# A change to a kernel

A Trainium2 kernel in raw Bass. Each change is traced through the code before it is run; then its result is given, and at the end why.

## The inputs

From the reference program:

~~~python
kernel_name = 'mk_gnn_resnorm_d2_gnn_r32_e8f6f0'
~~~

The reference program's inputs, by name, type and shape:

~~~text
x: float32 [512, 256]
src: int32 [16384]
dst: int32 [16384]
edge_attr_512: float32 [16384, 512]
L0_gnn_m0_w: float32 [512, 256]
L0_gnn_m0_b: float32 [256]
L0_gnn_m1_w: float32 [256, 256]
L0_gnn_m1_b: float32 [256]
L0_gnn_m2_w: float32 [256, 256]
L0_gnn_m2_b: float32 [256]
L0_gnn_d0_w: float32 [256, 1024]
L0_gnn_d0_b: float32 [1024]
L0_gnn_d1_w: float32 [1024, 1024]
L0_gnn_d1_b: float32 [1024]
L0_gnn_d2_w: float32 [1024, 256]
L0_gnn_d2_b: float32 [256]
L0_gnn_ln1_g: float32 [256]
L0_gnn_ln1_b: float32 [256]
L0_gnn_ln2_g: float32 [256]
L0_gnn_ln2_b: float32 [256]
L1_gnn_Wq: float32 [256, 256]
L1_gnn_Wk: float32 [256, 256]
L1_gnn_Wv: float32 [256, 256]
L1_gnn_O_w: float32 [256, 256]
L1_gnn_O_b: float32 [256]
L1_gnn_ln1_w: float32 [256]
L1_gnn_ln1_b: float32 [256]
L1_gnn_f1_w: float32 [256, 512]
L1_gnn_f1_b: float32 [512]
L1_gnn_f2_w: float32 [512, 256]
L1_gnn_f2_b: float32 [256]
L1_gnn_ln2_w: float32 [256]
L1_gnn_ln2_b: float32 [256]
L1_gnn_gru_w_ih: float32 [256, 768]
L1_gnn_gru_w_hh: float32 [256, 768]
L1_gnn_gru_b_ih: float32 [768]
L1_gnn_gru_b_hh: float32 [768]
~~~

## The kernel

This version passes the check below. Parts that the changes do not touch are left out, as marked.

~~~python
from contextlib import ExitStack
import concourse.bass as bass
from concourse import mybir
F32 = mybir.dt.float32
F32R = mybir.dt.float32r
BF16 = mybir.dt.bfloat16
FP16 = mybir.dt.float16
I32 = mybir.dt.int32
ALU = mybir.AluOpType
ACT = mybir.ActivationFunctionType
AX_X = mybir.AxisListType.X
P = 128
N = 512
H = 256
E = 16384
EIN = 512
D = 1024
HEADS = 8
DH = H // HEADS
BLK = 512
TB = BLK // P
NBLK = E // BLK
KE = EIN // P
KH = H // P
KD = D // P
NC = N // P
LN_EPS = 1e-5
PACK_BITS = 12
DIRECT = (NBLK - 2, NBLK - 1)
SORT_BLOCKS = (4,) * 6 + (3,) * 2
SORTS = len(SORT_BLOCKS)
SORT_FIRST = tuple(sum(SORT_BLOCKS[:s]) for s in range(SORTS))
COLS_SORT = max(SORT_BLOCKS) * TB
TILES = COLS_SORT + NC - 1
CHUNK = 5
SORT_TILES = tuple(n * TB + NC - 1 for n in SORT_BLOCKS)
CHUNKS = [(s, c, min(CHUNK, SORT_TILES[s] - c * CHUNK)) for s in range(SORTS) for c in range(-(-SORT_TILES[s] // CHUNK))]
NQ = len(CHUNKS)
COUNT_AFTER = (6, 13, 20, 26)
COUNTS = len(COUNT_AFTER) + 1
ROW = H + 3
RSQRT_SEED = 0x5F3759DF - (1 << 22)
COLS = {}
# ... lines 44 to 48 left out
NCOLS = _at
ROWS = {}
# ... lines 51 to 56 left out
NROWS = _at
def gnn_kernel(nc, x_rows_d, edges_d, src_d, dst_d, w0_d, w1_d, w2_d, m2b_d, cols_d, rows_d, d0_d, d1_d, d2_d,
               wqk_d, wv_d, wo_d, f1_d, f2_d, wih_d, whh_d, out_d):
    ctx = ExitStack()
    with ctx:
        mem = [ctx]
        def sb(name, shape, dt=F32):
            return mem[0].enter_context(nc.sbuf_tensor(name, shape, dt))
        def sem(name):
            return ctx.enter_context(nc.semaphore(name))
# ... lines 67 to 84 left out
        group_row = sb("group_row", [P, NC, SORTS])
        tile_no = sb("tile_no", [P, SORTS, TB, CHUNK])
        tile_past = sb("tile_past", [P, 3, SORTS, TB, CHUNK])
        rank = sb("rank", [P, NC, SORTS, COLS_SORT])
        place_f = sb("place_f", [P, SORTS * COLS_SORT])
# ... lines 90 to 96 left out
        mem[0] = w_hi_mem
        w_hi = sb("w_hi", [P, (KE + 2 * KH) * H], F32R)
        w_hi_mem.close()
        mem[0] = edge_mem
        w_hi_free = sb("w_hi_free", [P, (KE + 2 * KH) * H], I32)
        w_lo = sb("w_lo", [P, (KE + 2 * KH) * H], F32R)
        m2b = sb("m2b", [P, H])
        x_raw_mem = ExitStack()
# ... lines 105 to 110 left out
        x_lo = sb("x_lo", [P, 2, KE, BLK], F32R)
        m_out = sb("m_out", [P, KH, BLK])
        m0_hi = sb("m0_hi", [P, KH, BLK], F32R)
        m0_lo = sb("m0_lo", [P, KH, BLK], F32R)
        m1_hi = sb("m1_hi", [P, KH, BLK], F32R)
        m1_lo = sb("m1_lo", [P, KH, BLK], F32R)
        m2_in = sb("m2_in", [P, 2, 2 * H])
        m2 = sb("m2", [P, 2, TB, ROW])
        sorted_raw = sb("sorted_raw", [P, 2, CHUNK, ROW])
        sorted_hi = sb("sorted_hi", [P, 2, CHUNK, H], F32R)
# ... lines 121 to 126 left out
        no_weight = sb("no_weight", [P, P], FP16)
        tile_group = sb("tile_group", [P, SORTS, TB, CHUNK], I32)
        place = sb("place", [P, SORTS * COLS_SORT], I32)
        direct_src = sb("direct_src", [P, len(DIRECT) * TB])
        packed, packed_last = (w_raw[:, at:at + 2 * N].bitcast(I32).rearrange("p (r n) -> p r n", r=2) for at in (0, 2 * N))
        def flat(x, par):
            return x[:, par].rearrange("p k e -> p (k e)")
        HALF_X = KE * BLK // 2
# ... lines 135 to 137 left out
        direct_lo = [flat(x_free, 0)[:, HALF_X:], flat(x_hi, 1)[:, HALF_X:]]
        direct_hot = [x.rearrange("p (t n) -> p t n", t=TB) for x in direct_hot]
        direct_pack, direct_hi, direct_lo = ([x.rearrange("p (t n) -> p t n", t=TB) for x in xs]
                                             for xs in (direct_pack, direct_hi, direct_lo))
        part, part_late = w_raw[:, 2 * N:3 * N].bitcast(I32), w_hi_free[:, 0:N]
        edge_mem.close()
        node_mem = ExitStack()
# ... lines 145 to 204 left out
        ps = ctx.enter_context(nc.psum_tensor("ps", [P, 8, 512], F32))
        SUM, CNT = 4, 6
        group_sum = ps[:, SUM:SUM + 2].rearrange("p b (h f) -> p (b h) f", h=2)
        group_cnt = ps[:, CNT:CNT + 2].rearrange("p b (h n) -> p (b h) n", h=2)
        sorted_d = nc.dram_tensor("sorted_rows", (SORTS * TILES * P, ROW), F32, kind="Internal").ap()
        SCORE_BANK, OUT_BANK = (2, 6, 2), (0, 1, 3)
        D0_BANK = (4, 6, 7, 5)
        GRU_BANKS = (0, 4, 6, 0)
        NODE_HALF = (range(0, NC // 2), range(NC // 2, NC))
        NH = N // 2
        HALF = (slice(0, NH), slice(NH, N))
        def col(name, i):
            at, _ = COLS[name]
            return cols[:, at + i:at + i + 1]
        def span(name):
            at, size = ROWS[name]
            return at, at + size
        def row(name, lo=0, n=None):
            at, size = ROWS[name]
            return rows[:, at + lo:at + lo + (n or size)]
        def product_rows(c):
            return ps[:, 4 + c, 0:H]
        def sum_rows(c):
            return group_sum[:, c]
        def turned_bank(half, k):
            return ps[:, 2 + half, k * NH:(k + 1) * NH]
        def row_half(r):
            return r.rearrange("p (a f) -> p a f", a=1).to_broadcast([P, NC // 2, H])
        def bias_row(i):
            return bias_sum[:, i]
        def row_all(name):
            return row(name).rearrange("p (a f) -> p a f", a=1).to_broadcast([P, NC, H])
        x_loaded = [sem("x_loaded0"), sem("x_loaded1")]
        x0_loaded = [sem("x0_loaded0"), sem("x0_loaded1")]
        w_loaded = [sem(f"w_loaded{g}") for g in range(4)]
        m2b_loaded, idx_loaded = sem("m2b_loaded"), sem("idx_loaded")
        cols_loaded, early_loaded, rows_loaded = sem("cols_loaded"), sem("early_loaded"), sem("rows_loaded")
        d2_loaded, second_loaded = sem("d2_loaded"), sem("second_loaded")
        consts = sem("consts")
        ident_zero, ident_ready = sem("ident_zero"), sem("ident_ready")
        w_hi_done, w_split = sem("w_hi_done"), sem("w_split")
        idx_step, group_ready, ranked, placed = sem("idx_step"), sem("group_ready"), sem("ranked"), sem("placed")
        x_hi_done, x_lo_done = sem("x_hi_done"), sem("x_lo_done")
        l0_done, l1_done, l2_done = sem("l0_done"), sem("l1_done"), sem("l2_done")
        gelu0, gelu1, gelu2 = sem("gelu0"), sem("gelu1"), sem("gelu2")
        lo0_done, lo1_done = sem("lo0_done"), sem("lo1_done")
        m2_biased, ids_in = sem("m2_biased"), sem("ids_in")
        filled = [sem(f"filled{s}") for s in range(SORTS)]
        scattered = [sem("scattered0"), sem("scattered1")]
        reloaded = [sem("reloaded0"), sem("reloaded1")]
        sorted_hi_done, sorted_ready, sorted_summed = sem("sorted_hi_done"), sem("sorted_ready"), sem("sorted_summed")
        direct_split, direct_hot_done, direct_summed = sem("direct_split"), sem("direct_hot_done"), sem("direct_summed")
        count_out, count_step = sem("count_out"), sem("count_step")
        hat_ready, hat_turned, act_ready = sem("hat_ready"), sem("hat_turned"), sem("act_ready")
        skip_ready = sem("skip_ready")
        d0_done, d1_done, d2_done = sem("d0_done"), sem("d1_done"), sem("d2_done")
        gelu_out, gelu_split = sem("gelu_out"), sem("gelu_split")
        d1w_hi_done, d1w_split = sem("d1w_hi_done"), sem("d1w_split")
        d2w_hi_done, d2w_split = sem("d2w_hi_done"), sem("d2w_split")
        qkv_done, qkv_out = sem("qkv_done"), sem("qkv_out")
        scores_ready, exp_done = sem("scores_ready"), sem("exp_done")
        prod_ready, prod_summed = sem("prod_ready"), sem("prod_summed")
        x1_out, x1_ready, gathered = sem("x1_out"), sem("x1_ready"), sem("gathered")
        rz_weights = sem("rz_weights")
        wqk_ready = sem("wqk_ready")
        bias_sums, b_hi_done, b_split = sem("bias_sums"), sem("b_hi_done"), sem("b_split")
        o_done, f1_done, f1_relu, f2_done = sem("o_done"), sem("f1_done"), sem("f1_relu"), sem("f2_done")
        gru_done, rz_sig = sem("gru_done"), sem("rz_sig")
        cand_ready, cand_tanh = sem("cand_ready"), sem("cand_tanh")
        out_ready, out_stored = sem("out_ready"), sem("out_stored")
        dve_step = sem("dve_step")
        W = [slice(g * KH * H, (g + 1) * KH * H) for g in range(4)]
        K_HALF = (slice(0, KE // 2), slice(KE // 2, KE))
        block = ctx.enter_context(nc.Block())
        def wait(eng, s, value):
            if not isinstance(value, int) or value > 0:
                eng.wait_ge(s, value)
        LAG_PREP, LAG_SUM = 5, 6
        COUNTS_OUT_AT = tuple(q + LAG_SUM + 1 for q in COUNT_AFTER[:-1])
        def bank_x(b):
            return 2 + b % 2
        def bank_y(b):
            return 3 - b % 2
        def last_of_sort(q):
            return q + 1 == NQ or CHUNKS[q + 1][0] != CHUNKS[q][0]
        def place_of(b, t):
            sort = max(s for s in range(SORTS) if SORT_FIRST[s] <= b)
            return sort * COLS_SORT + (b - SORT_FIRST[sort]) * TB + t
        @block.sync
        def _(sp):
            def load_x(b):
                wait(sp, x_lo_done, 2 * (b - 1))
                sp.dma_start(x_raw[:, b % 2].rearrange("p k e -> p (k e)"), edges_d[b]).then_inc(x_loaded[b % 2], 16)
            def fill(s):
                rows_s = sorted_d[s * TILES * P:(s * TILES + SORT_TILES[s]) * P].rearrange("(t p) f -> p t f", p=P)
                all_rows = no_edge[:].rearrange("p (a f) -> p a f", a=1).to_broadcast([P, SORT_TILES[s], ROW])
                sp.dma_start(rows_s, all_rows).then_inc(filled[s], 16)
            def reload(q):
                sort, c, n = CHUNKS[q]
                if c == 0:
                    past = SORT_FIRST[sort] + SORT_BLOCKS[sort]
                    for par in range(2):
                        sp.wait_ge(scattered[par], 64 * ((past + 1 - par) // 2))
                if q >= 2:
                    sp.wait_ge(sorted_ready, q - 1)
                at = (sort * TILES + CHUNK * c) * P
                sp.dma_start(sorted_raw[:, q % 2, 0:n], sorted_d[at:at + n * P].rearrange("(t p) f -> p t f", p=P)
                             ).then_inc(reloaded[q % 2], 16)
            for g, (ws, ks) in enumerate(zip(W[:2], K_HALF)):
                sp.dma_start(w_raw[:, ws], w0_d[:, ws]).then_inc(w_loaded[g], 16)
                sp.dma_start(x_raw[:, 0, ks].rearrange("p k e -> p (k e)"),
# ... lines 316 to 322 left out
            for b in range(NBLK):
                if b + 3 < NBLK:
                    load_x(b + 3)
                if b % 4 == 1 and b // 4 + 1 < SORTS:
                    fill(b // 4 + 1)
                if b == NBLK - 6:
# ... lines 329 to 348 left out
        SECOND = 16 * 7
        @block.gpsimd
        def _(pool):
# ... lines 352 to 359 left out
                               pattern=[[1, P]], channel_multiplier=-1)
            pool.affine_select(out=ident[:], in_=ident[:], compare_op=ALU.not_equal, fill=1.0, base=0,
                               pattern=[[-1, P]], channel_multiplier=1).then_inc(ident_ready, 1)
            pool.iota(sort_row[:], [[TILES * P, SORTS]], base=0, channel_multiplier=0,
                      allow_small_or_imprecise_dtypes=True)
            pool.iota(tile_no[:], [[0, SORTS], [CHUNK, TB], [1, CHUNK]], base=0, channel_multiplier=0,
                      allow_small_or_imprecise_dtypes=True).then_inc(consts, 1)
            pool.memset(count[:], 0.0).then_inc(count_step, 1)
            for b in range(DIRECT[0]):
                if b >= 2:
                    pool.wait_ge(scattered[b % 2], 64 * (b // 2))
                if b == 0:
                    pool.wait_ge(placed, 1)
                pool.tensor_copy(m2[:, b % 2, :, H:ROW], edge_id[:, b * TB:(b + 1) * TB]).then_inc(ids_in, 1)
                if b in SORT_FIRST:
                    pool.wait_ge(filled[SORT_FIRST.index(b)], 16)
                pool.wait_ge(ids_in, b + 1)
                for t in range(TB):
                    pool.wait_ge(gelu2, 2 * b + t // 2 + 1)
                    at = place_of(b, t)
                    pool.indirect_dma_start(out=sorted_d, out_offset=bass.IndirectOffsetOnAxis(ap=place[:, at:at + 1], axis=0),
                                            in_=m2[:, b % 2, t], in_offset=None).then_inc(scattered[b % 2], 16)
            pool.wait_ge(rows_loaded, 16)
            for i, (norm_bias, bias) in enumerate((("ln1_b", "d2_b"), ("t_ln1_b", "f2_b"))):
                pool.tensor_tensor(bias_sum[:, i], row(norm_bias), row(bias), ALU.add).then_inc(bias_sums, 2)
            pool.wait_ge(second_loaded, SECOND)
            pool.tensor_tensor(w_rz[:], w_ih[:, :, 0:2 * H], w_hh[:, :, 0:2 * H], ALU.add).then_inc(rz_weights, 1)
            one = slice(0, 1)
            ih, hh = rows[one, slice(*span("b_ih"))], rows[one, slice(*span("b_hh"))]
            pool.tensor_tensor(b_gru[one, 0:2 * H], ih[:, 0:2 * H], hh[:, 0:2 * H], ALU.add).then_inc(bias_sums, 1)
            pool.tensor_copy(b_gru[one, 2 * H:3 * H], ih[:, 2 * H:3 * H]).then_inc(bias_sums, 1)
            pool.tensor_copy(b_gru[one, 3 * H:4 * H], hh[:, 2 * H:3 * H]).then_inc(bias_sums, 1)
        @block.scalar
        def _(act):
            act.dma_start(src_i[:], src_d).then_inc(idx_loaded, 16)
            act.dma_start(dst_i[:], dst_d).then_inc(idx_loaded, 16)
            act.dma_start(cols[:], cols_d).then_inc(cols_loaded, 16)
            act.dma_start(m2b[:], m2b_d[:, 0:H].to_broadcast([P, H])).then_inc(m2b_loaded, 16)
            def round_x(b):
                for h in range(2):
                    if h == 0:
                        act.wait_ge(x_loaded[b % 2], 16 * ((b + 1) // 2))
                        wait(act, l0_done, 2 * (b - 1))
                    nc.scalar.activation(x_hi[:, b % 2, K_HALF[h]], x_raw[:, b % 2, K_HALF[h]],
                                         ACT.Copy).then_inc(x_hi_done, 1)
            def gelu(done, out_hi, bank, bias, signal, b, m):
                act.wait_ge(done, 2 * b + m + 1)
                nc.scalar.activation(m_out[:, m], ps[:, bank], ACT.Gelu, bias=col(bias, m))
                nc.scalar.activation(out_hi[:, m], ps[:, bank], ACT.Gelu, bias=col(bias, m)).then_inc(signal, 1)
            def gelu_0(b, m):
                wait(act, lo1_done, 2 * (b - 1) + m + 1)
                gelu(l0_done, m0_hi, (1, bank_x(b - 1))[m], "m0_b", gelu0, b, m)
            def gelu_1(b, m):
                act.wait_ge(lo0_done, 2 * b + m + 1)
                gelu(l1_done, m1_hi, (0, bank_x(b))[m], "m1_b", gelu1, b, m)
            def gelu_2(b, h):
                act.wait_ge(m2_biased, 2 * b + h + 1)
                if h == 0:
                    wait(act, scattered[b % 2], 64 * (b // 2))
                two = slice(2 * h, 2 * h + 2)
                rows_in = m2_in[:, h].rearrange("p (t f) -> p t f", t=2)
                last = nc.scalar.activation(m2[:, b % 2, two, 0:H], rows_in, ACT.Gelu)
                if b in DIRECT:
                    i = DIRECT.index(b)
                    act.wait_ge(x_lo_done, 2 * DIRECT[0] + 2)
                    act.wait_ge(l0_done, 2 * b + 2)
                    last = nc.scalar.activation(direct_hi[i][:, two], rows_in, ACT.Gelu)
                last.then_inc(gelu2, 1)
            def round_sorted(q):
                _, _, n = CHUNKS[q]
                act.wait_ge(reloaded[q % 2], 16 * (q // 2 + 1))
                wait(act, sorted_summed, q - 1)
                nc.scalar.activation(sorted_hi[:, q % 2, 0:n], sorted_raw[:, q % 2, 0:n, 0:H],
                                     ACT.Copy).then_inc(sorted_hi_done, 1)
            def counts_out(s):
                if s < COUNTS - 2:
                    act.wait_ge(sorted_summed, COUNT_AFTER[s] + 1)
                else:
                    act.wait_ge(direct_summed, s - COUNTS + 3)
                if s < COUNTS - 1:
                    wait(act, count_step, 1 + 4 * s)
                into = packed if s < COUNTS - 1 else packed_last
                for r in range(2):
                    nc.scalar.activation(into[:, r], ps[:, CNT + r], ACT.Copy).then_inc(count_out, 1)
            for g, ws in enumerate(W):
                act.wait_ge(w_loaded[g], 16)
                nc.scalar.activation(w_hi[:, ws], w_raw[:, ws], ACT.Copy).then_inc(w_hi_done, 1)
                if g < 2:
                    act.wait_ge(x0_loaded[g], 16)
                    nc.scalar.activation(x_hi[:, 0, K_HALF[g]], x_raw[:, 0, K_HALF[g]], ACT.Copy).then_inc(x_hi_done, 1)
            act.wait_ge(cols_loaded, 16)
            round_x(1)
            gelu_0(0, 0)
            gelu_0(0, 1)
            round_x(2)
            for b in range(NBLK - 1):
                if b in COUNTS_OUT_AT:
                    counts_out(COUNTS_OUT_AT.index(b))
                gelu_1(b, 0)
                gelu_1(b, 1)
# ... lines 460 to 477 left out
            turned = [0]
            def affine(half, scale, bias):
                turned[0] += 1
                act.wait_ge(hat_turned, turned[0])
                for k in range(KH):
                    out, src = act_T[:, k, HALF[half]], turned_bank(half, k)
                    if scale:
                        nc.scalar.activation(out, src, ACT.Identity, bias=col(bias, k),
                                             scale=col(scale, k)).then_inc(act_ready, 1)
                    else:
                        nc.scalar.activation(out, src, ACT.Copy).then_inc(act_ready, 1)
            def round_d1w(m):
                if m >= 2:
                    act.wait_ge(d1_done, m - 1)
                nc.scalar.activation(d1w_hi[:, m % 2], d1_w[:, :, m * P:(m + 1) * P], ACT.Copy).then_inc(d1w_hi_done, 1)
            def gelu_split_out(i, out, bias, hi):
                if i >= 4:
                    act.wait_ge(gelu_split, i - 3)
                nc.scalar.activation(d_T[:, i % 4, 0:hi.shape[-1]], out, ACT.Gelu, bias=bias)
                nc.scalar.activation(hi, out, ACT.Gelu, bias=bias).then_inc(gelu_out, 1)
            act.wait_ge(early_loaded, 48)
            round_d1w(0)
            round_d1w(1)
            affine(0, "ln1_g", "ln1_b")
            for i in range(2 * KD):
# ... lines 503 to 505 left out
                act.wait_ge(d0_done, i + 1)
                gelu_split_out(i, ps[:, D0_BANK[m % 4], 0:NH], col("d0_b", m), d0_hi[:, m, HALF[half]])
            for m in range(KD):
                act.wait_ge(d1_done, m + 1)
                gelu_split_out(2 * KD + m, ps[:, m % 4], col("d1_b", m), d1_hi[:, m])
                if m + 2 < KD:
                    round_d1w(m + 2)
                if m in (3, 4):
                    act.wait_ge(d2_loaded, 16)
                    ks = slice((m - 3) * 4, (m - 3) * 4 + 4)
                    nc.scalar.activation(d2w_hi[:, ks], d2_w[:, ks], ACT.Copy).then_inc(d2w_hi_done, 1)
            def qkv(c):
                act.wait_ge(qkv_done, c + 1)
                nc.scalar.activation(qk_rows[:, c], ps[:, c % 2], ACT.Copy).then_inc(qkv_out, 1)
                nc.scalar.activation(v_rows[:, c], ps[:, 4 + c % 2, 0:H], ACT.Copy).then_inc(qkv_out, 1)
# ... lines 521 to 525 left out
            def exponential(c, at):
                act.wait_ge(scores_ready, at)
                nc.scalar.activation(probs[:, c], probs[:, c], ACT.Exp, scale=float(DH) ** -0.5).then_inc(exp_done, 1)
            def sums_out(c, at):
                act.wait_ge(prod_summed, at)
                nc.scalar.activation(x1[:, c], ps[:, OUT_BANK[c], 0:H], ACT.Copy).then_inc(x1_out, 1)
# ... lines 532 to 548 left out
            for half in range(2):
                affine(half, "t_ln1_w", "t_ln1_b")
                for pair in range(2):
                    act.wait_ge(f1_done, 2 * half + pair + 1)
                    for m in (2 * pair, 2 * pair + 1):
                        nc.scalar.activation(f1_T[:, m, HALF[half]], ps[:, pair, (m % 2) * NH:(m % 2 + 1) * NH], ACT.Relu,
                                             bias=col("f1_b", m)).then_inc(f1_relu, 1)
            affine(0, "t_ln2_w", "t_ln2_b")
            for c in range(NC):
# ... lines 558 to 569 left out
        def _(dve):
            def rest_x(b, h):
                dve.wait_ge(x_hi_done, 2 * b + h + 1)
                ks = K_HALF[h]
                nc.vector.tensor_tensor(x_lo[:, b % 2, ks], x_raw[:, b % 2, ks], x_hi[:, b % 2, ks].bitcast(F32),
                                        ALU.subtract).then_inc(x_lo_done, 1)
            def rest_w(g):
                dve.wait_ge(w_hi_done, g + 1)
                nc.vector.tensor_tensor(w_lo[:, W[g]], w_raw[:, W[g]], w_hi[:, W[g]].bitcast(F32),
                                        ALU.subtract).then_inc(w_split, 1)
            idx_steps = [0]
            def idx(ins):
                idx_steps[0] += 1
                ins.then_inc(idx_step, 1)
            def idx_wait():
                dve.wait_ge(idx_step, idx_steps[0])
            GROUP, LOCAL, FAR, NEAR = range(4)
            def group_edges():
# ... lines 588 to 593 left out
                idx_wait()
                for size in sorted(set(SORT_BLOCKS), reverse=True):
                    sorts = [s for s in range(SORTS) if SORT_BLOCKS[s] == size]
                    first, past = SORT_FIRST[sorts[0]] * TB, (SORT_FIRST[sorts[-1]] + size) * TB
# ... lines 598 to 609 left out
            def place_edges():
# ... lines 611 to 642 left out
                nc.vector.tensor_copy(place[:], place_f[:]).then_inc(placed, 1)
            def rest(hi, lo, signal, done, b, m):
                dve.wait_ge(signal, 2 * b + m + 1)
                nc.vector.tensor_tensor(lo[:, m], m_out[:, m], hi[:, m].bitcast(F32), ALU.subtract).then_inc(done, 1)
            def rest_0(b, m):
                rest(m0_hi, m0_lo, gelu0, lo0_done, b, m)
            def rest_1(b, m):
                rest(m1_hi, m1_lo, gelu1, lo1_done, b, m)
            def biased(b, h):
                dve.wait_ge(l2_done, 2 * b + h + 1)
                wait(dve, gelu2, 2 * b + h - 1)
                two = [P, 2, H]
                nc.vector.tensor_tensor(m2_in[:, h].rearrange("p (t f) -> p t f", t=2),
                                        ps[:, (bank_y(b), 0)[h]].rearrange("p (t f) -> p t f", t=2),
                                        m2b[:].rearrange("p (a f) -> p a f", a=1).to_broadcast(two), ALU.add).then_inc(m2_biased, 1)
            def hot_src(q):
                _, _, n = CHUNKS[q]
                dve.wait_ge(reloaded[q % 2], 16 * (q // 2 + 1))
                wait(dve, sorted_summed, q - 1)
                every = iota[:, 0:P].rearrange("p (a n) -> p a n", a=1).to_broadcast([P, n, P])
                local = sorted_raw[:, q % 2, 0:n, H:H + 1].to_broadcast([P, n, P])
                nc.vector.tensor_tensor(src_hot[:, q % 2, 0:n], every, local, ALU.is_equal)
            def hot_dst(q, t):
                _, _, n = CHUNKS[q]
                if t < n:
                    near, unit = (sorted_raw[:, q % 2, t, H + i:H + i + 1] for i in (1, 2))
                    nc.vector.tensor_scalar(pack_hot[:, q % 2, t], iota[:, 0:2 * P], near, unit, ALU.is_equal, ALU.mult)
            def rest_sorted(q):
                _, _, n = CHUNKS[q]
                dve.wait_ge(sorted_hi_done, q + 1)
                nc.vector.tensor_tensor(sorted_lo[:, q % 2, 0:n], sorted_raw[:, q % 2, 0:n, 0:H],
                                        sorted_hi[:, q % 2, 0:n].bitcast(F32), ALU.subtract).then_inc(sorted_ready, 1)
            def direct_hots(i):
                dve.wait_ge(l0_done, 2 * DIRECT[0] + 2)
                dve.wait_ge(x_lo_done, 2 * NBLK)
                for t in range(TB):
                    at = i * TB + t
                    nc.vector.tensor_scalar(direct_hot[i][:, t], iota[:], direct_src[:, at:at + 1], None, ALU.is_equal)
                    near, unit = (edge_id[:, DIRECT[i] * TB + t, j:j + 1] for j in (1, 2))
                    nc.vector.tensor_scalar(direct_pack[i][:, t], iota[:, 0:2 * P], near, unit, ALU.is_equal,
                                            ALU.mult).then_inc(direct_hot_done, 1)
            def rest_direct(b, h):
                i, two = DIRECT.index(b), slice(2 * h, 2 * h + 2)
                dve.wait_ge(gelu2, 2 * b + h + 1)
                nc.vector.tensor_tensor(direct_lo[i][:, two], m2[:, b % 2, two, 0:H], direct_hi[i][:, two].bitcast(F32),
                                        ALU.subtract).then_inc(direct_split, 1)
            def add_counts(s, r, far):
                dve.wait_ge(count_out, 2 * s + r + 1)
                dve.wait_ge(count_step, 1 + 4 * s + 2 * r + far)
                source = packed if s < COUNTS - 1 else packed_last
                field = part if s < COUNTS - 2 else part_late
                if far:
                    idx(nc.vector.tensor_scalar(field, source[:, r], PACK_BITS, None, ALU.logical_shift_right))
                else:
                    idx(nc.vector.tensor_scalar(field, source[:, r], (1 << PACK_BITS) - 1, None, ALU.bitwise_and))
                idx_wait()
                into = count[:, 2 * r:2 * r + 2, far * H:(far + 1) * H]
                nc.vector.tensor_tensor(into, into, field.rearrange("p (g n) -> p g n", g=2), ALU.add).then_inc(count_step, 1)
# ... lines 701 to 712 left out
            for b in range(NBLK - 1):
# ... lines 714 to 721 left out
                if q >= 0:
                    dve.wait_ge(reloaded[q % 2], 16 * (q // 2 + 1))
                    wait(dve, sorted_summed, q - 1)
                    hot_dst(q, 0)
                rest_1(b, 1)
# ... lines 727 to 738 left out
            def prepare(q):
                hot_src(q)
                for t in range(CHUNK):
                    hot_dst(q, t)
                rest_sorted(q)
# ... lines 744 to 757 left out
            def step(ins):
                steps[0] += 1
                ins.then_inc(dve_step, 1)
                return steps[0]
            def link(ins):
                dve.wait_ge(dve_step, step(ins))
# ... lines 764 to 779 left out
            def normed(src, out, c):
                return nc.vector.tensor_scalar(out[:, c], src[:, c], mean_var[:, c, 0:1], rstd[:, c:c + 1],
                                               ALU.subtract, ALU.mult)
            def sums_and_stats(chunks, done, product, add):
                written = []
                for c in chunks:
                    dve.wait_ge(done, c + 1)
                    written.append(step(nc.vector.tensor_tensor(res[:, c], product(c), add[:, c], ALU.add)))
                for c, at in zip(chunks, written):
                    dve.wait_ge(dve_step, at)
                    ins = nc.vector.bn_stats(stats[:, c], res[:, c])
                link(ins)
            def norm(half, done, product, add):
                sums_and_stats(NODE_HALF[half], done, product, add)
                moments(NODE_HALF[half])
                hats_written(half, lambda c: normed(res, hat, c))
            hats = [0]
            def hats_written(half, one):
                for c in NODE_HALF[half]:
                    one(c).then_inc(hat_ready, 1)
                hats[0] += len(NODE_HALF[half])
            def rows_after(half, weight, bias, add, hat_count):
                dve.wait_ge(hat_ready, hat_count)
                cs = slice(2 * half, 2 * half + 2)
                out = skip if add else h_rows
                link(nc.vector.tensor_tensor(out[:, cs], hat[:, cs], row_half(row(weight)), ALU.mult))
                nc.vector.tensor_tensor(out[:, cs], out[:, cs], row_half(add if add else row(bias)), ALU.add).then_inc(skip_ready, 1)
                skips[0] += 1
            skips = [0]
            def rest_d1w(m):
                dve.wait_ge(d1w_hi_done, m + 1)
                nc.vector.tensor_tensor(d1w_lo[:, m % 2], d1_w[:, :, m * P:(m + 1) * P], d1w_hi[:, m % 2].bitcast(F32),
                                        ALU.subtract).then_inc(d1w_split, 1)
            def rest_gelu(i, n, hi, lo):
                dve.wait_ge(gelu_out, i + 1)
                nc.vector.tensor_tensor(lo, d_T[:, i % 4, 0:n], hi.bitcast(F32), ALU.subtract).then_inc(gelu_split, 1)
# ... lines 816 to 834 left out
            for m in range(KD):
# ... lines 836 to 847 left out
                if m in (3, 4):
                    dve.wait_ge(d2w_hi_done, m - 2)
                    ks = slice((m - 3) * 4, (m - 3) * 4 + 4)
                    nc.vector.tensor_tensor(d2w_lo[:, ks], d2_w[:, ks], d2w_hi[:, ks].bitcast(F32),
                                            ALU.subtract).then_inc(d2w_split, 1)
            dve.wait_ge(skip_ready, skips[0])
            def between_norms(chunks):
                marks = [step(nc.vector.scalar_tensor_tensor(res[:, c], res[:, c], mean_var[:, c, 0:1], row("ln2_g"),
                                                             ALU.subtract, ALU.mult)) for c in chunks]
                for i, c in enumerate(chunks):
                    dve.wait_ge(dve_step, marks[i])
                    marks[i] = step(nc.vector.scalar_tensor_tensor(res[:, c], res[:, c], rstd[:, c:c + 1], skip2[:, c],
                                                                   ALU.mult, ALU.add))
                for i, c in enumerate(chunks):
                    dve.wait_ge(dve_step, marks[i])
                    ins = nc.vector.bn_stats(stats[:, c], res[:, c])
                link(ins)
# ... lines 865 to 875 left out
            def score_products(c):
                dve.wait_ge(qkv_out, 2 * c + 2)
                q = qk_rows[:, c, 0:H].rearrange("p (d h a) -> p d h a", h=HEADS, a=1).to_broadcast(score_pairs)
                k = qk_rows[:, c, H:2 * H].rearrange("p (d a g) -> p d a g", a=1, g=HEADS).to_broadcast(score_pairs)
                view = prod[c].rearrange("p (d h g) -> p d h g", h=HEADS, g=HEADS)
                return nc.vector.tensor_tensor(view, q, k, ALU.mult)
            def scores(c, at):
                dve.wait_ge(prod_summed, at)
                part_sums = ps[:, SCORE_BANK[c], 0:H].rearrange("p (d r) -> p r d", d=4)
                link(nc.vector.tensor_reduce(probs[:, c].rearrange("p h g -> p (h g)"), part_sums, AX_X, ALU.add))
            def each_g(t, c):
                return t[:, c * HEADS:(c + 1) * HEADS].rearrange("p (r a) -> p r a", a=1).to_broadcast([P, HEADS, HEADS])
            def less_top(c):
                link(nc.vector.tensor_reduce(top[:, c * HEADS:(c + 1) * HEADS], probs[:, c], AX_X, ALU.max))
                nc.vector.tensor_tensor(probs[:, c], probs[:, c], each_g(top, c), ALU.subtract).then_inc(scores_ready, 1)
            def softmax(c, at):
                dve.wait_ge(exp_done, at)
                one = slice(c * HEADS, (c + 1) * HEADS)
                link(nc.vector.tensor_reduce(total[:, one], probs[:, c], AX_X, ALU.add))
                link(nc.vector.reciprocal(total[:, one], total[:, one]))
                link(nc.vector.tensor_tensor(probs[:, c], probs[:, c], each_g(total, c), ALU.mult))
            def out_products(c):
                sm = probs[:, c].rearrange("p h (g a) -> p g h a", a=1).to_broadcast(pairs)
                v = v_rows[:, c].rearrange("p (g a d) -> p g a d", a=1, g=HEADS).to_broadcast(pairs)
                nc.vector.tensor_tensor(prod[c].rearrange("p (g h d) -> p g h d", h=HEADS, g=HEADS), sm, v,
                                        ALU.mult).then_inc(prod_ready, 1)
# ... lines 902 to 945 left out
            def candidate_in(c):
                dve.wait_ge(rz_sig, c + 1)
                bank = GRU_BANKS[c] + 1
                at = step(nc.vector.tensor_tensor(cand[:, c], ps[:, bank, H:2 * H], rz[:, c, 0:H], ALU.mult))
                kept_at = step(nc.vector.tensor_tensor(kept[:, c], h_rows[:, c], rz[:, c, H:2 * H], ALU.mult))
                dve.wait_ge(dve_step, at)
                nc.vector.tensor_tensor(cand[:, c], cand[:, c], ps[:, bank, 0:H], ALU.add).then_inc(cand_ready, 1)
                dve.wait_ge(dve_step, kept_at)
                link(nc.vector.tensor_tensor(kept[:, c], kept[:, c], xp[:, c], ALU.add))
            def gru_out(c):
                dve.wait_ge(cand_tanh, c + 1)
                link(nc.vector.tensor_tensor(res[:, c], one_less_z[:, c], cand[:, c], ALU.mult))
                link(nc.vector.tensor_tensor(res[:, c], res[:, c], kept[:, c], ALU.add))
                step(nc.vector.bn_stats(stats[:, c], res[:, c]))
            def last_norm(half):
                dve.wait_ge(dve_step, steps[0])
                moments(NODE_HALF[half])
                for c in NODE_HALF[half]:
                    normed(res, hat, c).then_inc(out_ready, 1)
            for c in range(NC):
                candidate_in(c)
                if c >= 1:
                    gru_out(c - 1)
                if c == 2:
                    last_norm(0)
            gru_out(NC - 1)
            last_norm(1)
        @block.tensor
        def _(pe):
            def w(n, k, m, part):
                at = ((0, KE, KE + KH)[n] + k) * H
                return part[:, at + m * P:at + (m + 1) * P]
            def passes(a_hi, a_lo, b_hi, b_lo):
                return (a_hi, b_hi), (a_hi, b_lo), (a_lo, b_hi)
            def layer_0(b, m):
                out = ps[:, (1, bank_x(b - 1))[m]]
                for k in range(KE):
                    if m == 0 and k % 2 == 0:
                        pe.wait_ge(x_lo_done, 2 * b + k // 2 + 1)
                        if b == 0:
                            pe.wait_ge(w_split, k // 2 + 1)
                    ops = passes(w(0, k, m, w_hi), w(0, k, m, w_lo), x_hi[:, b % 2, k], x_lo[:, b % 2, k])
                    for i, (left, right) in enumerate(ops):
                        last = nc.tensor.matmul(out, left, right, start=(k == 0 and i == 0), stop=(k == KE - 1 and i == 2))
                last.then_inc(l0_done, 1)
            def layer_1(b):
                if b:
                    pe.wait_ge(m2_biased, 2 * b)
                else:
                    pe.wait_ge(w_split, 3)
                for k in range(KH):
                    pe.wait_ge(lo0_done, 2 * b + k + 1)
                    for m in range(KH):
                        out = ps[:, (0, bank_x(b))[m]]
                        ops = passes(w(1, k, m, w_hi), w(1, k, m, w_lo), m0_hi[:, k], m0_lo[:, k])
                        for i, (left, right) in enumerate(ops):
                            last = nc.tensor.matmul(out, left, right, start=(k == 0 and i == 0),
                                                    stop=(k == KH - 1 and i == 2), skip_group_check=True)
                        if k == KH - 1:
                            last.then_inc(l1_done, 1)
            def layer_2(b):
                if b == 0:
                    pe.wait_ge(w_split, 4)
                for k in range(KH):
                    pe.wait_ge(lo1_done, 2 * b + k + 1)
                    at = (KE + KH + k) * H
                    for t in range(TB):
                        e = slice(t * P, (t + 1) * P)
                        out = ps[:, (bank_y(b), 0)[t // 2], (t % 2) * H:(t % 2 + 1) * H]
                        ops = passes(m1_hi[:, k, e], m1_lo[:, k, e], w_hi[:, at:at + H], w_lo[:, at:at + H])
                        for i, (left, right) in enumerate(ops):
                            last = nc.tensor.matmul(out, left, right, start=(k == 0 and i == 0 and t % 2 == 0),
                                                    stop=(k == KH - 1 and i == 2), skip_group_check=True)
                        if k == KH - 1 and t % 2:
                            last.then_inc(l2_done, 1)
            def rank_edges():
                pe.wait_ge(group_ready, 1)
                pe.wait_ge(ident_ready, 1)
                flat = group_hot[:].rearrange("p g s c -> p (g s) c")
                own = flat[:, :, COLS_SORT - 1:]
                nc.tensor.matmul(ps[:, CNT], all_ones[:], own, start=True, stop=True)
                for d in range(COLS_SORT):
                    last = nc.tensor.matmul(ps[:, CNT + 1], all_ones[:] if d else before_me[:],
                                            flat[:, :, COLS_SORT - 1 - d:2 * COLS_SORT - 1 - d], start=(d == 0),
                                            stop=(d == COLS_SORT - 1))
                last.then_inc(ranked, 1)
            def clear(bank):
                nc.tensor.matmul(ps[:, bank], no_weight[:], iota[:], start=True, stop=True, skip_group_check=True)
            def sum_sorted(q):
                sort, c, n = CHUNKS[q]
                if q == 0:
                    pe.wait_ge(placed, 1)
                    clear(SUM)
                    clear(SUM + 1)
                if q == 0 or q - 1 in COUNT_AFTER:
                    if q:
                        pe.wait_ge(count_out, 2 * COUNT_AFTER.index(q - 1) + 2)
                    clear(CNT)
                    clear(CNT + 1)
                _, groups = nc.values_load_multi_w_load_instructions(
                    tile_group[0:1, sort, c, 0:n], engines=[mybir.EngineType.PE], min_val=0, max_val=NC - 1)
                pe.wait_ge(sorted_ready, q + 1)
                for t in range(n):
                    g = bass.ds(groups[t], 1)
                    hot = src_hot[:, q % 2, t]
                    nc.tensor.matmul(group_sum[:, g], hot, sorted_hi[:, q % 2, t], start=False, stop=False,
                                     skip_group_check=True)
                    nc.tensor.matmul(group_sum[:, g], hot, sorted_lo[:, q % 2, t], start=False, stop=True,
                                     skip_group_check=True)
                    last = nc.tensor.matmul(group_cnt[:, g], hot, pack_hot[:, q % 2, t], start=False, stop=True,
                                            skip_group_check=True)
                last.then_inc(sorted_summed, 1)
            def sum_direct(b):
                i = DIRECT.index(b)
                for t in range(TB):
                    pe.wait_ge(direct_hot_done, i * TB + t + 1)
                    if t % 2 == 0:
                        pe.wait_ge(direct_split, 2 * i + t // 2 + 1)
                    for g in range(NC):
                        hot = direct_hot[i][:, t, g * P:(g + 1) * P]
                        nc.tensor.matmul(group_sum[:, g], hot, direct_hi[i][:, t], start=False, stop=False, skip_group_check=True)
                        nc.tensor.matmul(group_sum[:, g], hot, direct_lo[i][:, t], start=False, stop=True, skip_group_check=True)
                        last = nc.tensor.matmul(group_cnt[:, g], hot, direct_pack[i][:, t], start=False, stop=True,
                                                skip_group_check=True)
                last.then_inc(direct_summed, 1)
            def keep_warm(products, bank):
                for _ in range(products):
                    nc.tensor.matmul(ps[:, bank, 0:P], ident[:], ident[:], start=True, stop=True)
            rank_edges()
            keep_warm(16, 0)
# ... lines 1076 to 1096 left out
            def turn_rows(src, half):
                for i, c in enumerate(NODE_HALF[half]):
                    hats[0] += 1
                    pe.wait_ge(hat_ready, hats[0])
                    for k in range(KH):
                        last = nc.tensor.transpose(turned_bank(half, k)[:, i * P:(i + 1) * P], src[:, c, k * P:(k + 1) * P],
                                                   ident[:])
                last.then_inc(hat_turned, 1)
                acts[0] += KH
                return acts[0]
            def to_columns(weights, chunks, m, rhs, half, out):
                for k in range(chunks):
                    last = nc.tensor.matmul(out, weights[:, k, m * P:(m + 1) * P], rhs[:, k, HALF[half]], start=(k == 0),
                                            stop=(k == chunks - 1))
                return last
            def to_rows(lhs, chunks, weights, half, done):
                for c in NODE_HALF[half]:
                    for k in range(chunks):
                        last = nc.tensor.matmul(product_rows(c), lhs[:, k, c * P:(c + 1) * P], weights[:, k],
                                                start=(k == 0), stop=(k == chunks - 1))
                    last.then_inc(done, 1)
            pe.wait_ge(early_loaded, 48)
            turned = [turn_rows(hat, 0), None]
# ... lines 1120 to 1128 left out
            for m in range(KD):
# ... lines 1130 to 1132 left out
                for k in range(KD):
                    if m == 0:
                        pe.wait_ge(gelu_split, KD + k + 1)
                    ops = passes(d1w_hi[:, m % 2, k], d1w_lo[:, m % 2, k], d0_hi[:, k], d0_lo[:, k])
                    for i, (a, b) in enumerate(ops):
                        last = nc.tensor.matmul(ps[:, m % 4], a, b, start=(k == 0 and i == 0),
                                                stop=(k == KD - 1 and i == 2))
                last.then_inc(d1_done, 1)
            pe.wait_ge(d2w_split, 2)
            for c in range(NC):
                for k in range(KD):
                    if c == 0:
                        pe.wait_ge(gelu_split, 2 * KD + k + 1)
                    e = slice(c * P, (c + 1) * P)
                    ops = passes(d1_hi[:, k, e], d1_lo[:, k, e], d2w_hi[:, k], d2w_lo[:, k])
                    for i, (a, b) in enumerate(ops):
                        last = nc.tensor.matmul(product_rows(c), a, b, start=(k == 0 and i == 0),
                                                stop=(k == KD - 1 and i == 2))
                last.then_inc(d2_done, 1)
            keep_warm(14, 0)
# ... lines 1153 to 1155 left out
            def qkv(c):
                pe.wait_ge(act_ready, turned[c // 2])
                if c >= 2:
                    pe.wait_ge(qkv_out, 2 * c - 2)
                for bank, weights, width in ((c % 2, wqk_turned, 2 * H), (4 + c % 2, wv, H)):
                    for k in range(KH):
                        last = nc.tensor.matmul(ps[:, bank, 0:width], act_T[:, k, c * P:(c + 1) * P], weights[:, k],
                                                start=(k == 0), stop=(k == KH - 1))
                last.then_inc(qkv_done, 1)
            sums = [0]
            def add_up(c, bank):
                sums[0] += 1
                pe.wait_ge(prod_ready, sums[0])
                for j in range(HEADS):
                    last = nc.tensor.matmul(ps[:, bank, 0:H], ident[:], prod[c][:, j * H:(j + 1) * H],
                                            start=(j == 0), stop=(j == HEADS - 1))
                last.then_inc(prod_summed, 1)
            def gather(s):
                if s < NC - 1:
                    pe.wait_ge(x1_out, s + 1)
                else:
                    pe.wait_ge(x1_ready, 1)
                for c in range(NC):
                    last = nc.tensor.matmul(product_rows(c), count[:, s, c * P:(c + 1) * P], x1[:, s], start=(s == 0),
                                            stop=(s == NC - 1))
                    if s == NC - 1 and c % 2:
                        last.then_inc(gathered, 1)
            qkv(0)
# ... lines 1184 to 1242 left out
def kernel(**inputs):
# ... lines 1244 to 1247 left out
    def chunked(w):
        return np.ascontiguousarray(w.reshape(-1, P, w.shape[1]).transpose(1, 0, 2).reshape(P, -1))
# ... lines 1250 to 1273 left out
    aps = [nc.dram_tensor(f"in_{n}_dram", v.shape, mybir.dt.from_np(v.dtype), kind="ExternalInput").ap() for n, v in data]
    out = nc.dram_tensor("out_dram", (NC, P, H), F32, kind="ExternalOutput").ap()
# ... lines 1276 to 1279 left out
~~~

## The check

Each version is built for the chip and then run in the instruction-level simulator with its race detector on. The run must end, and the outputs must be finite and agree with the reference within bounds. A version can fail by a data race, a semaphore race, a deadlock, NaN or inf, wrong values, a read of memory that it has not written, or a refusal by the build. The simulator fills memory that was never written with NaN and refuses most reads of bytes that still belong to an earlier tile.

## Change 1, to the kernel above

~~~diff
--- before.py
+++ after.py
@@ -247,6 +247,7 @@
         x_hi_done, x_lo_done = sem("x_hi_done"), sem("x_lo_done")
         l0_done, l1_done, l2_done = sem("l0_done"), sem("l1_done"), sem("l2_done")
         gelu0, gelu1, gelu2 = sem("gelu0"), sem("gelu1"), sem("gelu2")
+        gelu0_hi, gelu1_hi = sem("gelu0_hi"), sem("gelu1_hi")
         lo0_done, lo1_done = sem("lo0_done"), sem("lo1_done")
         m2_biased, ids_in = sem("m2_biased"), sem("ids_in")
         filled = [sem(f"filled{s}") for s in range(SORTS)]
@@ -402,16 +403,15 @@
                         wait(act, l0_done, 2 * (b - 1))
                     nc.scalar.activation(x_hi[:, b % 2, K_HALF[h]], x_raw[:, b % 2, K_HALF[h]],
                                          ACT.Copy).then_inc(x_hi_done, 1)
-            def gelu(done, out_hi, bank, bias, signal, b, m):
+            def gelu(done, out_hi, bank, bias, rest_done, rests, hi_signal, signal, b, m):
                 act.wait_ge(done, 2 * b + m + 1)
-                nc.scalar.activation(m_out[:, m], ps[:, bank], ACT.Gelu, bias=col(bias, m))
-                nc.scalar.activation(out_hi[:, m], ps[:, bank], ACT.Gelu, bias=col(bias, m)).then_inc(signal, 1)
+                nc.scalar.activation(out_hi[:, m], ps[:, bank], ACT.Gelu, bias=col(bias, m)).then_inc(hi_signal, 1)
+                wait(act, rest_done, rests)
+                nc.scalar.activation(m_out[:, m], ps[:, bank], ACT.Gelu, bias=col(bias, m)).then_inc(signal, 1)
             def gelu_0(b, m):
-                wait(act, lo1_done, 2 * (b - 1) + m + 1)
-                gelu(l0_done, m0_hi, (1, bank_x(b - 1))[m], "m0_b", gelu0, b, m)
+                gelu(l0_done, m0_hi, (1, bank_x(b - 1))[m], "m0_b", lo1_done, 2 * (b - 1) + m + 1, gelu0_hi, gelu0, b, m)
             def gelu_1(b, m):
-                act.wait_ge(lo0_done, 2 * b + m + 1)
-                gelu(l1_done, m1_hi, (0, bank_x(b))[m], "m1_b", gelu1, b, m)
+                gelu(l1_done, m1_hi, (0, bank_x(b))[m], "m1_b", lo0_done, 2 * b + m + 1, gelu1_hi, gelu1, b, m)
             def gelu_2(b, h):
                 act.wait_ge(m2_biased, 2 * b + h + 1)
                 if h == 0:
@@ -994,28 +994,36 @@
                 else:
                     pe.wait_ge(w_split, 3)
                 for k in range(KH):
+                    pe.wait_ge(gelu0_hi, 2 * b + k + 1)
+                    for m in range(KH):
+                        out = ps[:, (0, bank_x(b))[m]]
+                        nc.tensor.matmul(out, w(1, k, m, w_hi), m0_hi[:, k], start=(k == 0), stop=False, skip_group_check=True)
+                        nc.tensor.matmul(out, w(1, k, m, w_lo), m0_hi[:, k], start=False, stop=False, skip_group_check=True)
                     pe.wait_ge(lo0_done, 2 * b + k + 1)
                     for m in range(KH):
                         out = ps[:, (0, bank_x(b))[m]]
-                        ops = passes(w(1, k, m, w_hi), w(1, k, m, w_lo), m0_hi[:, k], m0_lo[:, k])
-                        for i, (left, right) in enumerate(ops):
-                            last = nc.tensor.matmul(out, left, right, start=(k == 0 and i == 0),
-                                                    stop=(k == KH - 1 and i == 2), skip_group_check=True)
+                        last = nc.tensor.matmul(out, w(1, k, m, w_hi), m0_lo[:, k], start=False, stop=(k == KH - 1),
+                                                skip_group_check=True)
                         if k == KH - 1:
                             last.then_inc(l1_done, 1)
             def layer_2(b):
                 if b == 0:
                     pe.wait_ge(w_split, 4)
                 for k in range(KH):
-                    pe.wait_ge(lo1_done, 2 * b + k + 1)
+                    pe.wait_ge(gelu1_hi, 2 * b + k + 1)
                     at = (KE + KH + k) * H
                     for t in range(TB):
                         e = slice(t * P, (t + 1) * P)
                         out = ps[:, (bank_y(b), 0)[t // 2], (t % 2) * H:(t % 2 + 1) * H]
-                        ops = passes(m1_hi[:, k, e], m1_lo[:, k, e], w_hi[:, at:at + H], w_lo[:, at:at + H])
-                        for i, (left, right) in enumerate(ops):
-                            last = nc.tensor.matmul(out, left, right, start=(k == 0 and i == 0 and t % 2 == 0),
-                                                    stop=(k == KH - 1 and i == 2), skip_group_check=True)
+                        for part in (w_hi, w_lo):
+                            nc.tensor.matmul(out, m1_hi[:, k, e], part[:, at:at + H], stop=False, skip_group_check=True,
+                                             start=(k == 0 and part is w_hi and t % 2 == 0))
+                    pe.wait_ge(lo1_done, 2 * b + k + 1)
+                    for t in range(TB):
+                        e = slice(t * P, (t + 1) * P)
+                        out = ps[:, (bank_y(b), 0)[t // 2], (t % 2) * H:(t % 2 + 1) * H]
+                        last = nc.tensor.matmul(out, m1_lo[:, k, e], w_hi[:, at:at + H], start=False, stop=(k == KH - 1),
+                                                skip_group_check=True)
                         if k == KH - 1 and t % 2:
                             last.then_inc(l2_done, 1)
             def rank_edges():
~~~

### Trace

1. The hunks in order, without judgement.
   - Hunk 1 adds two semaphores, `gelu0_hi` and `gelu1_hi`.
   - Hunk 2 reorders `gelu`. The `out_hi[:, m]` activation now comes first and increments `hi_signal`. Then comes the wait on `rest_done`, then the `m_out[:, m]` activation with `signal`. The leading waits on `lo1_done` (`gelu_0`) and `lo0_done` (`gelu_1`) move between the two activations. Buffers: `m0_hi`, `m1_hi`, `m_out`; banks 1, `bank_x(b - 1)`, 0, `bank_x(b)`.
   - Hunk 3a splits `layer_1`. The two products with `m0_hi` start after `gelu0_hi`, and the `m0_lo` product after `lo0_done`. Banks 0 and `bank_x(b)`.
   - Hunk 3b splits `layer_2` likewise on `gelu1_hi` and `lo1_done`. Banks `bank_y(b)` and 0.

2. Names and counts. Each `gelu_0(b, m)` increments `gelu0_hi` once, in the order m = 0, 1, so block b, chunk k brings it to 2b + k + 1, which is what `layer_1` awaits. `gelu1_hi` counts the same way. At b = 0 the moved wait has `rests` = 2·(−1) + m + 1 = −1 and 0, and `wait` skips values that are not positive. For b = 1 they are 1 and 2; for b = 31 they are 61 and 62. Only ACT increments the new semaphores, and only PE waits on them. The loop name `part` in `layer_2` is local to that function. The counts agree.

3. Can the early write of `m0_hi[:, m]` in `gelu_0(b, m)` overtake readers of block b − 1? Those are PE's `layer_1(b - 1)` and DVE's `rest_0(b - 1, m)`. The printed ACT loop has `gelu_1(b, 0)` and `gelu_1(b, 1)` first; the call of `gelu_0(b + 1, ...)` is in lines left out, after them in the same trip or later. `gelu_1(b - 1, 1)` does `act.wait_ge(done, 2 * b + m + 1)` on `l1_done`, that is 2(b − 1) + 2, fired by the last `layer_1(b - 1)` matmul. The Trainium skill's page on TensorE says that matmuls complete in program order, so all reads by PE are over. That layer had itself awaited `lo0_done` 2(b − 1) + 2, so DVE's reads are over too. For b = 1 the values are `l1_done` 2 and `lo0_done` 2. Closed by the `l1_done` wait.

4. The same question for `m1_hi[:, m]` in `gelu_1(b, m)`: its readers are `layer_2(b - 1)` and `rest_1(b - 1, m)`. The writer waits for `l1_done` 2b + m + 1, and `layer_1(b)` begins with `pe.wait_ge(m2_biased, 2 * b)`. `biased(b - 1, 1)` waits for `l2_done` 2b, and `layer_2(b - 1)` still awaited `lo1_done` 2b. At b = 31 that is `m2_biased` 62 after `l2_done` 62. The chain holds.

5. `m_out[:, m]` is shared by the two layers. `gelu_0(b, m)` overwrites it after `lo1_done` 2(b − 1) + m + 1, when `rest_1(b - 1, m)` has read it. `gelu_1(b, m)` does so after `lo0_done` 2b + m + 1, when `rest_0(b, m)` has read it. The moved wait still stands directly before the write that needs it. `rest` awaits `signal`, now on the later activation, and the hi activation is earlier on ACT, whose queue the skill calls strict FIFO; its page on PSUM says that engine-attached updates fire on completion. Both of `rest`'s operands are covered.

6. Does the earlier start of `layer_1` overwrite a bank still being read by ACT? `gelu_0(b, m)` reads banks 1 and `bank_x(b - 1)`. `layer_1(b)` writes banks 0 and `bank_x(b)`. For b = 0 the reads are banks 1 and 3 and the writes 0 and 2; for b = 1 the reads are 1 and 2 and the writes 0 and 3. They are disjoint. The previous tenants of bank 0 and of `bank_y(b - 1)` = `bank_x(b)` were read by `biased(b - 1, ...)`, covered by `m2_biased` 2b. No overlap here.

7. Does the earlier start of `layer_2` do so? `gelu_1(b, m)` reads `ps[:, (0, bank_x(b))[m]]`, so m = 0 reads bank 0, twice: once for `m1_hi[:, 0]`, then for `m_out[:, 0]`. `layer_2(b)` writes `ps[:, (bank_y(b), 0)[t // 2], ...]`, so t = 2 and 3 write bank 0.
   - Before the change, k = 0 of `layer_2` awaited `lo1_done` 2b + 1, which follows `gelu1`, after both reads.
   - After it, k = 0 awaits only `gelu1_hi` 2b + 1, attached to the first activation. ACT's second activation of bank 0 is still to run at that moment.

8. Run b = 0. `l1_done` reaches 1, then 2. ACT runs `activation(m1_hi[:, 0], ps[:, 0])`, and `gelu1_hi` becomes 1. `wait(act, lo0_done, 1)` is already met, since `l1_done` needed `lo0_done` 2. ACT starts `activation(m_out[:, 0], ps[:, 0])`, with 512 columns. PE, freed by `gelu1_hi` ≥ 1 (`w_split` ≥ 4 does not depend on this activation), issues t = 0 and t = 1 to bank 3, four matmuls of 256 columns, then t = 2 to bank 0 with `start=True`. No semaphore lies between ACT's `m_out` read and that write; the first wait that covers it, `lo1_done` 1, comes after all four values of t.

9. Could a left-out line on PE close it? Lines 1076 to 1096, holding the block loop, are not shown. No printed wait inside `layer_2` orders the pair, and the printed `layer_0` waits only for `x_lo_done` and `w_split`. A sorted chunk cannot stand between at b = 0, as the first sort covers blocks 0 to 3. A middle trip, b = 16, repeats the case with `gelu1_hi` 33 against `gelu1` 33; the last, b = 31, with 63. For k = 1 the `lo1_done` 2b + 1 wait has passed, so bank 0 is no longer at issue, and bank `bank_x(b)` is not written by `layer_2`. The fault is bank 0 at k = 0.

10. Remaining checks. In `layer_2` the first `w_hi` product at even t carries `start`, and the odd half finds cleared bits, so accumulation order is intact; in `layer_1` the first `w_hi` product of each m carries `start`. No cycle appears: `l1_done` already follows `lo0_done`, and the moved `lo1_done` wait concerns the earlier block.

11. Weighing. The only fault found is an unordered pair on bank 0: ACT's second Gelu read in `gelu_1(b, 0)` against PE's t = 2 write in `layer_2(b)`. The Trainium skill's page on PSUM treats a TensorE write and a ScalarE read of one bank and quadrant as a collision. Corrupted `m_out` would also spoil `m1_lo`, but the race is expected to be reported first, at the first block. The forecast is a data race.

Verdict before the run: it fails with a data race (chance of passing: 4 in 100).

### Result

The version failed with a data race.

~~~text
PsumBankConflict: PSUM bank conflict (core 0): PE WRITE(ps) and the earlier Activation READ(ps) both use PSUM bank 0, partitions 0-31, and nothing orders them: the earlier instruction is Activation instruction #20 and engine PE is only synchronized with Activation instructions through #19.
Prior Instruction I-864 : ACT Activation wait:S[lo0_done]>=1 out=[dt.float32@m_out_set:[[1024, 128], [1, 512]]] in=[dt.float32@ps_set:[[4096, 128], [1, 512]], dt.float32@cols_set+2:[[36, 128], [1, 1]], 1, 0] func=ActivationFunctionType.Gelu  update:S[gelu1]++1
Current Instruction I-3768 :  PE Matmult out=[dt.float32@ps_set:[[4096, 128], [1, 256]]] in=[dt.float32r@w_hi_set+1536:[[2048, 128], [1, 256]], dt.float32r@m1_hi_set+256:[[1024, 128], [1, 128]]] start_tensor_calc=True stop_tensor_calc=False tile_size=(128, 128) tile_position=(0, 0) 
~~~

## Trying a fix

Steps 7 and 8 found this. I-864 is the `m_out[:, 0]` activation updating `gelu1`, Activation #20. I-3768 is `layer_2(0)`'s first t = 2 write to bank 0, synchronized only through #19. Needed: `gelu1` 2b + 1 before that write, leaving t = 0, 1 early.

~~~diff
--- before.py
+++ after.py
@@ -1016,4 +1016,6 @@
                         e = slice(t * P, (t + 1) * P)
                         out = ps[:, (bank_y(b), 0)[t // 2], (t % 2) * H:(t % 2 + 1) * H]
+                        if k == 0 and t == 2:
+                            pe.wait_ge(gelu1, 2 * b + 1)
                         for part in (w_hi, w_lo):
                             nc.tensor.matmul(out, m1_hi[:, k, e], part[:, at:at + H], stop=False, skip_group_check=True,
~~~

`gelu1` 2b + 1 fires when the second read of bank 0 completes, so t = 2 and t = 3 follow it. Only ACT raises `gelu1`, in order, so the count is sound. The later `lo1_done` 2b + 1 already needs that event, so no new cycle arises. Bank `bank_y(b)` was freed by `lo0_done` 2b + 2. The remaining risk is a left-out use of a bank or of `m0_hi`; a pass is likely. Chance of passing: 91 in 100.

The patched version passed the check.

The pass confirms that the `gelu1` wait closes the bank 0 race and that no second fault was behind it in the simulator; the patched version was not run on a chip. The patch cures the fault with the event that the write needs. At k = 0, tiles t = 2 and 3 now wait for `gelu1`, though still not for `lo1_done`; t = 0 and 1, k = 1 and `layer_1` keep the start that the change gave them. The printed code shows no other place to mend.

## Why change 1 failed

The deciding rule, on the PSUM page of the Trainium skill, is that a TensorE write and a ScalarE read may not meet in one bank and quadrant, so something must order them. Before the change, `lo1_done` stood in front of the t = 2 write and followed `gelu1`, which followed both reads. On a chip, overlap raises `PSUM_COLLISION` and mostly corrupts the reads, so it can be harmed; not run.

The trace in hindsight. Steps 7 and 8 decided it, and they hold: in step 8, "four matmuls of 256 columns" is right, recounted as two tiles times two parts. Steps 3 and 9 rested partly on left-out loops, on ACT and PE. The failing run settles step 9's doubt: no hidden wait orders the pair at its first occurrence.

To carry over. When a signal moves to an earlier one of several accesses to a PSUM bank, check whether anything that it releases on another engine reaches the same bank and quadrant before a wait covers the later accesses.
